# A change to a kernel

A Trainium2 kernel in raw Bass. Each change is traced through the code before it is run; then its result is given, and at the end why.

## The inputs

The reference program's inputs, by name, type and shape:

~~~text
x: float32 [32, 32, 512]
ctx_768: float32 [32, 257, 384]
mask_BxS2_bk0: bool [32, 257]
L0_xattn_ln_x_g: float32 [384]
L0_xattn_ln_x_b: float32 [384]
L0_xattn_ln_l_g: float32 [512]
L0_xattn_ln_l_b: float32 [512]
L0_xattn_qn_g: float32 [64]
L0_xattn_kn_g: float32 [64]
L0_xattn_Wq: float32 [512, 512]
L0_xattn_Wkv: float32 [1024, 384]
L0_xattn_Wlkv: float32 [1024, 512]
L0_xattn_Wo: float32 [512, 512]
L0_xattn_bo: float32 [512]
L0_attn_W: float32 [1536, 512]
L0_attn_b: float32 [1536]
L0_ffn_router_w: float32 [8, 512]
L0_ffn_lora_down: float32 [8, 16, 512]
L0_ffn_lora_up: float32 [8, 512, 16]
L1_xattn_Wq: float32 [512, 512]
L1_xattn_bq: float32 [512]
L1_xattn_Wk: float32 [384, 512]
L1_xattn_bk: float32 [512]
L1_xattn_Wv: float32 [384, 512]
L1_xattn_bv: float32 [512]
L1_xattn_Wo: float32 [512, 512]
L1_xattn_bo: float32 [512]
L1_attn_Wq1: float32 [512, 512]
L1_attn_Wk1: float32 [512, 512]
L1_attn_Wq2: float32 [512, 512]
L1_attn_Wk2: float32 [512, 512]
L1_attn_Wv: float32 [512, 512]
L1_attn_Wout: float32 [512, 512]
L1_ffn_router_w: float32 [8, 512]
L1_ffn_wg: float32 [8, 1024, 512]
L1_ffn_wu: float32 [8, 1024, 512]
L1_ffn_wd: float32 [8, 512, 1024]
~~~

## The kernel

This version passes the check below. Parts that the changes do not touch are left out, as marked.

~~~python
from contextlib import ExitStack
import numpy as np
import concourse.bass as bass
from concourse import mybir
F32, F16, BF16 = mybir.dt.float32, mybir.dt.float16, mybir.dt.bfloat16
U8, I32 = mybir.dt.uint8, mybir.dt.int32
ALU = mybir.AluOpType
ACT = mybir.ActivationFunctionType
AX = mybir.AxisListType
ds = bass.ds
P = 128
B, S, D = 32, 32, 512
SC, DC = 257, 384
CK, XK = D // P, DC // P
TOK = B * S
NT = TOK // P
BPT = P // S
FULL = SC - 1
KEYS = FULL + S + 1
# ... lines 20 to 31 left out
WAT = {}
# ... lines 33 to 47 left out
STARTS = {"kh0": 1, "kh1": 1, "vl_lo": 1, "hT0_lo": 1, "hT1_lo": 1, "vlat_out0": 16, "vlat_out1": 16,
          "c0_kh": 1, "c0_vlo": 1, "c0_ktlo": 1, "c0_ss": 1, "c0_olo": 2, "c0_exp": 2, "c0_kt": 1, "c0_pt": 1,
          "c0_z": 3, "c0_zlo": 1, "d_klo": 1, "d_vlo": 1, "d_z": 1, "d_exp": 1, "d_pt": 1,
          "e_mf": 2, "e_x": 1, "e_given": 1, "e_turned": 1, "e_down": 1}
class Signals:
    def __init__(self, nc, starts, stage):
        self.nc, self.made, self.starts, self.stage = nc, {}, starts, stage
    def begin(self, engine, *names):
        for name in names:
            engine.sem_inc(self[name], self.starts[name])
    def passed(self, engine, who):
        engine.sem_inc(self[f"{self.stage}_{who}_passed"], 1)
    def __getitem__(self, name):
# ... lines 61 to 72 stand in the diff
        self.stat, self.rstd, self.done = sig[name + "_stat"], sig[name + "_rstd"], sig[name + "_norm"]
        self.w = work
    def stats(self, dve, u, n, src, rows=P):
        st, mv, _ = self.w[u]
        dve.bn_stats(st[0:rows, :], src).then_inc(self.stat, 1)
        dve.wait_ge(self.stat, n * 3 + 1)
        self.sig.passed(dve, "dve")
        dve.bn_aggr(mv[0:rows, 0:2], st[0:rows, :]).then_inc(self.stat, 1)
        dve.wait_ge(self.stat, n * 3 + 2)
        dve.tensor_scalar(mv[0:rows, 2:3], mv[0:rows, 1:2], EPS, None, ALU.add).then_inc(self.stat, 1)
    def power(self, pool, u, n, half, rows=P):
        _, mv, rs = self.w[u]
        pool.wait_ge(self.stat, n * 3 + 3)
        pool.tensor_tensor(rs[0:rows, :], mv[0:rows, 2:3], half[0:rows, 0:1], ALU.pow).then_inc(self.rstd, 1)
    def scale(self, dve, u, n, src, y, rows=P):
        _, mv, rs = self.w[u]
        dve.wait_ge(self.rstd, n + 1)
        dve.tensor_scalar(y, src, mv[0:rows, 0:1], rs[0:rows, 0:1], ALU.subtract, ALU.mult).then_inc(self.done, 1)
# ... lines 91 to 94 left out
    nc.clear_and_free_semaphores(list(st["sig"].made.values()))
    nc.all_engine_barrier()
def perceiver(nc, d, out):
    ctx = ExitStack()
    with ctx:
        sb = lambda c, name, shape, dt=F32: c.enter_context(nc.sbuf_tensor(name, shape, dt))
        X = sb(ctx, "X", [P, NT, D])
        XT = sb(ctx, "XT", [P, 2, CK, TOK], F16)
        vecs = sb(ctx, "vecs", [P, VTOTAL])
        vecs16 = sb(ctx, "vecs16", [P, VTOTAL])
        ident = sb(ctx, "ident", [P, P])
        LG = sb(ctx, "LG", [P, NT, E1])
        mhalf = sb(ctx, "mhalf", [P, 8])
        work = [[sb(ctx, f"st{u}", [P, 6]), sb(ctx, f"mv{u}", [P, 4]), sb(ctx, f"rs{u}", [P, 1])] for u in range(2)]
        st = dict(nc=nc, d=d, out=out, sb=sb, X=X, XT=XT, LG=LG, vecs=vecs, vecs16=vecs16, ident=ident,
# ... lines 110 to 112 left out
        st["vrem1"] = nc.dram_tensor("vrem1", (B, 2 * D), F16, kind="Internal").ap()
        st["K1R"] = sb(ctx, "K1R", [P, 2, CK, B], F16)
# ... lines 115 to 126 left out
def load_weights(st, c, block, tag, first, cols, dst, base=0):
    nc, sig, d = st["nc"], st["sig"], st["d"]
# ... lines 129 to 132 left out
    def sync(sp):
        for n, (a, w) in enumerate(pieces):
            if n >= STAGES:
                sp.wait_ge(lo_done, n - STAGES + 1)
            sp.dma_start(ring[n % STAGES][:, 0:w], d["W"][:, first + a:first + a + w]).then_inc(came[n % STAGES], 16)
    def scalar(act):
        for n, (a, w) in enumerate(pieces):
            act.wait_ge(came[n % STAGES], 16 * (n // STAGES + 1))
            act.activation(dst[:, 0, base + a:base + a + w], ring[n % STAGES][:, 0:w], ACT.Copy, scale=WS).then_inc(hi_done, 1)
    def vector(dve):
        for n, (a, w) in enumerate(pieces):
            dve.wait_ge(came[n % STAGES], 16 * (n // STAGES + 1))
            dve.wait_ge(hi_done, n + 1)
            dve.scalar_tensor_tensor(dst[:, 1, base + a:base + a + w], ring[n % STAGES][:, 0:w], WS,
                                     dst[:, 0, base + a:base + a + w], ALU.mult, ALU.subtract).then_inc(lo_done, 1)
    return sync, scalar, vector, (lo_done, len(pieces))
def latents(st):
    nc, d, sig, sb = st["nc"], st["d"], st["sig"], st["sb"]
    X, XT, KL, KR, K1R = st["X"], st["XT"], st["KL"], st["KR"], st["K1R"]
    vecs, vecs16, ident, mhalf = st["vecs"], st["vecs16"], st["ident"], st["mhalf"]
    with ExitStack() as c:
        W = sb(c, "W1", [P, 2, CK * 3 * D], F16)
# ... lines 155 to 169 left out
        pT = [c.enter_context(nc.psum_tensor(f"pT{u}", [P, D], F32)) for u in range(2)]
        pQ, pK, pV = (c.enter_context(nc.psum_tensor(n, [P, D], F32)) for n in ("pQ", "pK", "pV"))
# ... lines 172 to 174 left out
        first = load_weights(st, kvc, block, "wlat", WAT["q0"], CK * 3 * D, W)
# ... lines 176 to 181 left out
        def _(sp):
# ... lines 183 to 201 left out
            sp.dma_start(st["vrem1"], vl[1][0:B, :, :].rearrange("p a n -> p (a n)")).then_inc(sig["vrem_out"], 16)
# ... lines 203 to 206 left out
        def _(pool):
            pool.memset(ident[:, :], 0.0).then_inc(sig["consts"], 1)
# ... lines 209 to 216 left out
            pool.tensor_scalar(rows[:, :, 0:FULL], mask8[:, :, 0:FULL], 1.0, -MASKED, ALU.subtract, ALU.mult).then_inc(sig["consts"], 1)
            pool.tensor_scalar(rows[:, :, KEYS - 1:KEYS], mask8[:, :, FULL:SC], 1.0, -MASKED, ALU.subtract, ALU.mult).then_inc(sig["consts"], 1)
# ... lines 219 to 247 left out
        def _(dve):
# ... lines 249 to 255 left out
            with dve.Fori(0, NT // 2) as pair_no:
# ... lines 257 to 266 left out
                for u in range(2):
# ... lines 268 to 275 left out
                    dve.tensor_tensor(LT[u][:, 1, :, :], z[u][:, :].rearrange("p (k n) -> p k n", k=CK),
                                      LT[u][:, 0, :, :], ALU.subtract).then_inc(sig["lat_lo"], 1)
                for u in range(2):
# ... lines 279 to 286 left out
                    for i, dst, g in ((0, XT, "qg"), (1, KL, "kg")):
                        dve.wait_ge(sig[f"hT{i}_hi"], t + 1)
                        dve.scalar_tensor_tensor(dst[:, 1, :, ds(t * P, P)], pH[i][:, :].rearrange("p (k n) -> p k n", k=CK),
                                                 vecs[:, VAT[g]:VAT[g] + 1], dst[:, 0, :, ds(t * P, P)],
                                                 ALU.mult, ALU.subtract).then_inc(sig[f"hT{i}_lo"], 1)
# ... lines 292 to 299 left out
            dve.tensor_tensor(LT[0][:, 1, 0:XK, 0:B], z[0][:, 0:XK * B].rearrange("p (k n) -> p k n", k=XK),
                              LT[0][:, 0, 0:XK, 0:B], ALU.subtract).then_inc(sig["lat_lo"], 1)
            dve.wait_ge(sig["lat_hi"], NT + 2)
            dve.tensor_tensor(remTh[:, 1, :, :], remT[:, :, :], remTh[:, 0, :, :], ALU.subtract).then_inc(sig["lat_lo"], 1)
# ... lines 304 to 315 left out
            for k in range(CK):
                dve.wait_ge(sig["k1r_hi"], CK)
                dve.scalar_tensor_tensor(K1R[:, 1, k, :], pH[0][:, k * B:(k + 1) * B],
                                         vecs16[:, VAT["bk1"] + k:VAT["bk1"] + k + 1], K1R[:, 0, k, :],
                                         ALU.add, ALU.subtract).then_inc(sig["k1r_lo"], 1)
# ... lines 321 to 422 left out
def cross0(st):
    nc, d, sig, sb = st["nc"], st["d"], st["sig"], st["sb"]
    XT, KL, KR, vecs, ident, mhalf = st["XT"], st["KL"], st["KR"], st["vecs"], st["ident"], st["mhalf"]
    W = st["W12"][:, :, :].rearrange("p a (k n) -> p a k n", k=XK)
    SCALE = HD0 ** -0.5
    with ExitStack() as c:
        cx = [sb(c, f"cx{u}", [P, 2, DC]) for u in range(2)]
        v3 = [sb(c, f"v3_{u}", [S + 1, 2, D], F16) for u in range(2)]
# ... lines 431 to 434 left out
        khat = [sb(c, f"khat{u}", [P, 2, CK, KEYS], F16) for u in range(2)]
        vb = [sb(c, f"vb{u}", [P, 2, 2, D], F16) for u in range(2)]
        qbd = [sb(c, f"qbd{u}", [P, 2, CK, P], F16) for u in range(2)]
        pr = sb(c, "probs", [P, 2, KEYS])
        mx, nm, rsum, rinv = (sb(c, n, [P, 2]) for n in ("cmx", "cnm", "crsum", "crinv"))
        PT = sb(c, "cPT", [P, 2, 2, 2, P], F16)
        PTt = sb(c, "cPTt", [S + 1, 2, 2, P], F16)
        ones = sb(c, "cones", [1, P], BF16)
        ps = lambda n, s: c.enter_context(nc.psum_tensor(n, s, F32))
        pT, pK, pV, pKT, pP, pO = (ps(n, [P, D]) for n in ("cpT", "cpK", "cpV", "cpKT", "cpP", "cpO"))
        pS = ps("cpS", [P, 2, 512])
# ... lines 446 to 448 left out
        def walk(eng, body, before=None, after=None):
# ... lines 450 to 514 left out
        def _(dve):
# ... lines 516 to 541 left out
            def key_low(q, u, i):
                dve.wait_ge(sig["c0_kthi"], q + 1)
                cols = slice(i * P, (i + 1) * P)
                dve.scalar_tensor_tensor(khat[u][:, 1, :, cols], pKT[:, :].rearrange("p (k n) -> p k n", k=CK),
                                         vecs[:, VAT["kg"]:VAT["kg"] + 1], khat[u][:, 0, :, cols], ALU.mult, ALU.subtract)\
                   .then_inc(sig["c0_ktlo"], 1)
            def gather(b, u):
                dve.tensor_copy(khat[u][:, :, :, FULL:FULL + S], KL[:, :, :, ds(b * S, S)]).then_inc(sig["c0_side"], 1)
                dve.tensor_copy(khat[u][:, :, :, KEYS - 1:KEYS], KR[:, :, :, ds(b, 1)]).then_inc(sig["c0_side"], 1)
                for j in range(2):
                    for k in range(2):
                        at = (2 * k + j) * S
                        dve.tensor_copy(qbd[u][j * HD0:(j + 1) * HD0, :, k::2, at:at + S],
                                        XT[j * HD0:(j + 1) * HD0, :, k::2, ds(b * S, S)]).then_inc(sig["c0_side"], 1)
            def softmax_max(b):
                dve.wait_ge(sig["c0_s"], b + 1)
                dve.tensor_reduce(mx[:, :], pS[:, :, 0:KEYS], AX.X, ALU.max).then_inc(sig["c0_mx"], 1)
                dve.wait_ge(sig["c0_mx"], b + 1)
                dve.tensor_scalar(nm[:, :], mx[:, :], -SCALE, None, ALU.mult).then_inc(sig["c0_nm"], 1)
            def softmax_scale(b):
                dve.wait_ge(sig["c0_exp"], 2 * b + 2 + STARTS["c0_exp"])
                dve.reciprocal(rinv[:, :], rsum[:, :]).then_inc(sig["c0_rinv"], 1)
                dve.wait_ge(sig["c0_rinv"], b + 1)
                for g in range(2):
                    dve.tensor_scalar(pr[:, g, :], pr[:, g, :], rinv[:, g:g + 1], None, ALU.mult).then_inc(sig["c0_pr"], 1)
            def probs_low(b):
                dve.wait_ge(sig["c0_pthi"], 2 * b + 2)
                dve.tensor_tensor(PT[:, 1, :, :, :].rearrange("p g i n -> p (g i n)"), pP[:, :],
                                  PT[:, 0, :, :, :].rearrange("p g i n -> p (g i n)"), ALU.subtract).then_inc(sig["c0_ptlo"], 1)
                dve.tensor_tensor(PTt[:, 1, :, :].rearrange("p g n -> p (g n)"), pO[0:S + 1, 0:2 * P],
                                  PTt[:, 0, :, :].rearrange("p g n -> p (g n)"), ALU.subtract).then_inc(sig["c0_ptlo"], 1)
            def out_low(b):
                dve.wait_ge(sig["c0_ohi"], 2 * b + 2)
                o = pO[:, 256:512].rearrange("p (k n) -> p k n", k=CK)
                for j in range(2):
                    rows = slice(j * HD0, (j + 1) * HD0)
                    dve.tensor_tensor(XT[rows, 1, :, ds(b * S, S)], o[rows, :, j * S:(j + 1) * S],
                                      XT[rows, 0, :, ds(b * S, S)], ALU.subtract).then_inc(sig["c0_olo"], 1)
# ... lines 580 to 615 left out
        def _(act):
# ... lines 617 to 636 left out
            def exps(b):
                act.wait_ge(sig["c0_nm"], b + 1)
                act.wait_ge(sig["c0_pt"], b + STARTS["c0_pt"])
                for g in range(2):
                    act.activation(pr[:, g, :], pS[:, g, 0:KEYS], ACT.Exp, bias=nm[:, g:g + 1], scale=SCALE,
                                   accum_out=rsum[:, g:g + 1]).then_inc(sig["c0_exp"], 1)
            def probs_high(b):
                act.wait_ge(sig["c0_pt"], b + 1 + STARTS["c0_pt"])
                act.activation(PT[:, 0, :, :, :].rearrange("p g i n -> p (g i n)"), pP[:, :], ACT.Copy).then_inc(sig["c0_pthi"], 1)
                act.activation(PTt[:, 0, :, :].rearrange("p g n -> p (g n)"), pO[0:S + 1, 0:2 * P], ACT.Copy)\
                   .then_inc(sig["c0_pthi"], 1)
            def out_high(b):
                act.wait_ge(sig["c0_o"], b + 1)
                o = pO[:, 256:512].rearrange("p (k n) -> p k n", k=CK)
                for j in range(2):
                    rows = slice(j * HD0, (j + 1) * HD0)
                    act.activation(XT[rows, 0, :, ds(b * S, S)], o[rows, :, j * S:(j + 1) * S], ACT.Copy)\
                       .then_inc(sig["c0_ohi"], 1)
# ... lines 655 to 677 left out
        def _(pe):
            sig.begin(pe, "c0_kt", "c0_pt")
            hl = lambda t, *ix: (t[(slice(None), 0, *ix)], t[(slice(None), 1, *ix)])
# ... lines 681 to 719 left out
            def outputs(b, u):
# ... lines 721 to 723 left out
                for k in range(CK):
                    g, h = k // 2, (2 * k) % 4
                    o = pO[:, 256 + k * 64:256 + (k + 1) * 64]
                    qs, fs = slice(h * S, (h + 2) * S), slice(k * P, (k + 1) * P)
# ... lines 728 to 795 left out
class Turn:
    def __init__(self, sig, name, ready, y, bank, LT, ident):
        self.sig, self.n, self.ready, self.y, self.bank, self.LT, self.ident = sig, name, ready, y, bank, LT, ident
    def turn(self, pe):
        def f(t, u):
            pe.wait_ge(self.ready, t + 1)
            for k in range(CK):
                i = pe.transpose(self.bank[u][:, k * P:(k + 1) * P], self.y[u][:, k * P:(k + 1) * P], self.ident[:, :])
            i.then_inc(self.sig[self.n + "_T"], 1)
# ... lines 805 to 809 left out
        def f(t, u):
            src, hi, _ = self.parts(t, u)
            act.wait_ge(self.sig[self.n + "_T"], t + 1)
            act.activation(hi, src, ACT.Copy).then_inc(self.sig[self.n + "_hi"], 1)
        return f
    def low(self, dve):
        def f(t, u):
            src, hi, lo = self.parts(t, u)
            dve.wait_ge(self.sig[self.n + "_hi"], t + 1)
            dve.tensor_tensor(lo, src, hi, ALU.subtract).then_inc(self.sig[self.n + "_lo"], 1)
        return f
def middle(st):
    nc, d, sig, sb = st["nc"], st["d"], st["sig"], st["sb"]
    X, XT, vecs16, ident, mhalf = st["X"], st["XT"], st["vecs16"], st["ident"], st["mhalf"]
    with ExitStack() as c:
        cols = WAT["q1"] + CK * D - WAT["o0"]
        W = sb(c, "W3", [P, 2, cols], F16)
        w3 = lambda n, m, k=CK: W[:, :, WAT[n] - WAT["o0"]:WAT[n] - WAT["o0"] + k * m].rearrange("p a (k n) -> p a k n", k=k)
        Wo, Wqkv, Wd, Wu, Wr, Wq1 = w3("o0", D), w3("qkv0", 3 * D), w3("down", P), w3("up", D, 1), w3("r0", E0), w3("q1", D)
        two = lambda n, s, dt=F32: [sb(c, f"mid_{n}{u}", s, dt) for u in range(2)]
# ... lines 830 to 844 left out
        load = load_weights(st, lc, block, "w3", WAT["o0"], cols, W)
# ... lines 846 to 849 left out
        hl = lambda t, *ix: (t[(slice(None), 0, *ix)], t[(slice(None), 1, *ix)])
# ... lines 851 to 858 left out
        def _(pool):
# ... lines 860 to 866 left out
            pool.affine_select(out=sel[:, :].rearrange("p (b s) -> p b s", b=BPT), in_=sel[:, :].rearrange("p (b s) -> p b s", b=BPT),
                               compare_op=ALU.not_equal, fill=1.0, base=0,
                               pattern=[[-S, BPT], [0, S]], channel_multiplier=1).then_inc(sig["m_const"], 1)
            by_pairs(pool, [lambda t, u, n=n: n.power(pool, u, t, mhalf) for n in (na, nb, nq)])
        @block.vector
        def _(dve):
# ... lines 873 to 883 left out
            def qk_low(t, u):
                for n, (dst, b, nm) in enumerate(((qT, bB, "m_q"), (kT, bC, "m_k"))):
                    dve.wait_ge(sig[nm + "_hi"], CK * t + CK)
                    for k in range(CK):
                        dve.scalar_tensor_tensor(dst[u][:, 1, k, :], b[u][:, k * P:(k + 1) * P], bias("bqk0", n * CK + k),
                                                 dst[u][:, 0, k, :], ALU.add, ALU.subtract).then_inc(sig[nm + "_lo"], 1)
# ... lines 890 to 892 left out
            def value_low(t, u):
                dve.wait_ge(sig["m_v_hi"], t + 1)
                dve.tensor_tensor(v[u][:, 1, :], zt[u][:, :], v[u][:, 0, :], ALU.subtract).then_inc(sig["m_v_lo"], 1)
            def soft(t, u):
# ... lines 897 to 900 left out
                dve.wait_ge(sig["m_sc"], BPT * t + BPT)
# ... lines 902 to 904 left out
            def soft_low(t, u):
                dve.wait_ge(sig["m_ex"], t + 1)
                dve.reciprocal(rs[u][:, 1:2], rs[u][:, 0:1]).then_inc(sig["m_an"], 1)
                dve.wait_ge(sig["m_an"], 2 * t + 1)
                dve.tensor_scalar(ex[u][:, :], ex[u][:, :], rs[u][:, 1:2], None, ALU.mult).then_inc(sig["m_an"], 1)
                dve.wait_ge(sig["m_a_hi"], BPT * t + BPT)
                for g in range(BPT):
                    r = slice(g * S, (g + 1) * S)
                    dve.tensor_tensor(aB[u][r, 1, r], ex[u][r, :], aB[u][r, 0, r], ALU.subtract).then_inc(sig["m_a_lo"], 1)
# ... lines 914 to 934 left out
            def down_low(t, u):
                dve.wait_ge(sig["m_d_hi"], t + 1)
                dve.tensor_tensor(dT[u][:, 1, :], bT[u][:, 0:P], dT[u][:, 0, :], ALU.subtract).then_inc(sig["m_d_lo"], 1)
# ... lines 938 to 945 left out
            def q1_low(t, u):
                dve.wait_ge(sig["m_q1_hi"], CK * t + CK)
                for k in range(CK):
                    dst = XT[:, :, k, ds(t * P, P)]
                    dve.scalar_tensor_tensor(dst[:, 1, :], bC[u][:, k * P:(k + 1) * P], bias("bq1", k), dst[:, 0, :],
                                             ALU.add, ALU.subtract).then_inc(sig["m_q1_lo"], 1)
# ... lines 952 to 962 left out
        def _(act):
# ... lines 964 to 971 left out
            def value_high(t, u):
                act.wait_ge(sig["m_vz"], t + 1)
                act.activation(v[u][:, 0, :], zt[u][:, :], ACT.Copy).then_inc(sig["m_v_hi"], 1)
# ... lines 975 to 978 left out
            def soft_high(t, u):
                act.wait_ge(sig["m_an"], 2 * t + 2)
                for g in range(BPT):
                    r = slice(g * S, (g + 1) * S)
                    act.activation(aB[u][r, 0, r], ex[u][r, :], ACT.Copy).then_inc(sig["m_a_hi"], 1)
# ... lines 984 to 986 left out
            def down_high(t, u):
                act.wait_ge(sig["m_dT"], t + 1)
                act.activation(dT[u][:, 0, :], bT[u][:, 0:P], ACT.Copy).then_inc(sig["m_d_hi"], 1)
            def q1_high(t, u):
                act.wait_ge(sig["m_q1"], t + 1)
                for k in range(CK):
                    act.activation(XT[:, 0, k, ds(t * P, P)], bC[u][:, k * P:(k + 1) * P], ACT.Identity,
# ... lines 994 to 1000 left out
        def _(pe):
            pe.wait_ge(*load[3])
            pe.wait_ge(sig["m_const"], 6)
            def rows_times(dst, left, w, at, n=D):
                for k in range(CK):
                    i = product(pe, dst, left(k), (w[:, 0, k, at:at + n], w[:, 1, k, at:at + n]), k == 0, k == CK - 1)
                return i
            def out_proj(t, u):
                rows_times(bA[u][:, :], lambda k: hl(XT, k, ds(t * P, P)), Wo, 0).then_inc(sig["m_o"], 1)
            def qkv(t, u):
                pe.wait_ge(sig["m_ta_lo"], t + 1)
                for dst, at in ((bB, 0), (bC, D)):
                    for m in range(CK):
                        for k in range(CK):
                            a = at + m * P
                            i = product(pe, dst[u][:, m * P:(m + 1) * P], (Wqkv[:, 0, k, a:a + P], Wqkv[:, 1, k, a:a + P]),
                                        hl(LT[u], k), k == 0, k == CK - 1)
                i.then_inc(sig["m_qk"], 1)
                rows_times(bA[u][:, :], lambda k: hl(LT[u], k), Wqkv, 2 * D).then_inc(sig["m_v"], 1)
            def scores(t, u):
                pe.wait_ge(sig["m_q_lo"], CK * t + CK)
                pe.wait_ge(sig["m_k_lo"], CK * t + CK)
                for k in range(CK):
                    i = product(pe, bT[u][:, 0:P], hl(kT[u], k), hl(qT[u], k), k == 0, k == CK - 1)
                i.then_inc(sig["m_s"], 1)
            def attend(t, u):
                pe.wait_ge(sig["m_a_lo"], BPT * t + BPT)
                pe.wait_ge(sig["m_v_lo"], t + 1)
                product(pe, bA[u][:, :], hl(aB[u]), hl(v[u])).then_inc(sig["m_ao"], 1)
            def lora_down(t, u):
                pe.wait_ge(sig["m_tb_lo"], t + 1)
                rows_times(bB[u][:, 0:8], lambda k: hl(LT[u], k), Wr, 0, 8).then_inc(sig["m_lg"], 1)
                rows_times(bA[u][:, 0:P], lambda k: hl(LT[u], k), Wd, 0, P).then_inc(sig["m_dn"], 1)
# ... lines 1034 to 1036 left out
            def turn_down(t, u):
                pe.wait_ge(sig["m_dg"], t + 1)
                pe.transpose(bT[u][:, 0:P], dg[u][:, :], ident[:, :]).then_inc(sig["m_dT"], 1)
            def lora_up(t, u):
                pe.wait_ge(sig["m_d_lo"], t + 1)
                product(pe, bB[u][:, :], hl(dT[u]), hl(Wu, 0)).then_inc(sig["m_up"], 1)
            def queries(t, u):
                pe.wait_ge(sig["m_tq_lo"], t + 1)
                for m in range(CK):
                    for k in range(CK):
                        a = m * P
                        i = product(pe, bC[u][:, m * P:(m + 1) * P], (Wq1[:, 0, k, a:a + P], Wq1[:, 1, k, a:a + P]),
                                    hl(LT[u], k), k == 0, k == CK - 1)
# ... lines 1050 to 1057 left out
def walk(eng, body, before=None, after=None):
# ... lines 1059 to 1064 left out
    body(B - 1, 1, True, False)
    if after:
        after()
def cross1(st):
    nc, d, sig, sb = st["nc"], st["d"], st["sig"], st["sb"]
    XT, K1R, vecs, vecs16, ident = st["XT"], st["K1R"], st["vecs"], st["vecs16"], st["ident"]
    SCALE = HD1 ** -0.5 / (WS * WS)
    G = CK
    with ExitStack() as c:
        W = sb(c, "W4", [P, 2, 2 * XK * D], F16)
# ... lines 1075 to 1081 stand in the diff
        qbd = [sb(c, f"dq{u}", [P, 2, CK, P], F16) for u in range(2)]
# ... lines 1083 to 1089 stand in the diff
        pV, pO, pS = ps("dpV", [P, D]), ps("dpO", [P, G, P]), ps("dpS", [P, G, 512])
        block = c.enter_context(nc.Block())
        lc = c.enter_context(ExitStack())
        load = load_weights(st, lc, block, "w4", WAT["k1"], 2 * XK * D, W)
        hl = lambda t, *ix: (t[(slice(None), 0, *ix)], t[(slice(None), 1, *ix)])
        @block.sync
        def _(sp):
            def context(b, u, wait):
                if wait:
                    sp.wait_ge(sig["d_xlo"], b - 1)
                sp.dma_start(xT[u][:, :, :], d["ctxT"][ds(b, 1), :, :, :].rearrange("a p k n -> p (a k) n"))\
                  .then_inc(sig[f"d_x{u}"], 16)
# ... lines 1102 to 1114 stand in the diff
                tail(i * 2 + 2, 0, True)
                context(i * 2 + 4, 0, True)
                tail(i * 2 + 3, 1, True)
            context(B - 1, 1, True)
            tail(B - 2, 0, True)
            tail(B - 1, 1, True)
        @block.gpsimd
# ... lines 1122 to 1131 stand in the diff
        @block.vector
        def _(dve):
            sig.begin(dve, "d_klo", "d_vlo", "d_z")
            load[2](dve)
            dve.wait_ge(sig["d_const"], 2)
            def high(b, u):
                dve.wait_ge(sig[f"d_x{u}"], 8 * b + (16 - 8 * u))
# ... lines 1139 to 1146 stand in the diff
                                             vecs16[:, VAT["bk1"] + m:VAT["bk1"] + m + 1], khat[u][:, 0, m, 0:FULL],
                                             ALU.add, ALU.subtract).then_inc(sig["d_klo"], 1)
            def value_low(q, u, i):
# ... lines 1150 to 1175 stand in the diff
                    r = slice(j * S, (j + 1) * S)
                    dve.tensor_tensor(zo[r, :, :], pO[r, :, r],
                                      vecs[r, VAT["bv1"]:VAT["bv1"] + CK].unsqueeze(2).broadcast_to([S, CK, S]), ALU.add)\
                       .then_inc(sig["d_z"], 1)
            def out_low(b):
                dve.wait_ge(sig["d_ohi"], b + 1)
                dst = XT[:, :, :, ds(b * S, S)]
                dve.tensor_tensor(dst[:, 1, :, :], zo[:, :, :], dst[:, 0, :, :], ALU.subtract).then_inc(sig["d_olo"], 1)
            def body(b, u, prev, nxt):
                if prev:
# ... lines 1186 to 1210 stand in the diff
                        act.wait_ge(sig["d_k"], 2 * b + m // 2 + 1)
                    act.activation(khat[u][:, 0, m, 0:FULL], pK[m // 2][:, (m % 2) * FULL:(m % 2 + 1) * FULL], ACT.Identity,
                                   bias=vecs16[:, VAT["bk1"] + m:VAT["bk1"] + m + 1]).then_inc(sig["d_khi"], 1)
# ... lines 1214 to 1245 stand in the diff
            sig.begin(pe, "d_pt")
            pe.wait_ge(*load[3])
            def keys(b, u):
                pe.wait_ge(sig["d_xlo"], b + 1)
                for m in range(CK):
                    if m % 2 == 0:
                        pe.wait_ge(sig["d_klo"], (CK * b - CK + m + 2 if not isinstance(b, int) or b else 0) + STARTS["d_klo"])
                    for k in range(XK):
                        i = product(pe, pK[m // 2][:, (m % 2) * FULL:(m % 2 + 1) * FULL], hl(Wk, k, slice(m * P, (m + 1) * P)),
                                    hl(LT[u], k), k == 0, k == XK - 1)
                    if m % 2:
                        i.then_inc(sig["d_k"], 1)
            def values(q, u, i):
                pe.wait_ge(sig["d_vlo"], q + STARTS["d_vlo"])
                for k in range(XK):
                    m = product(pe, pV[:, :], hl(LT[u], k, slice(i * P, (i + 1) * P)), hl(Wv, k), k == 0, k == XK - 1)
# ... lines 1262 to 1291 stand in the diff
                    scores(b - 1, 1 - u)
                keys(b, u)
                values(2 * b, u, 0)
                if prev:
                    turn_probs(b - 1)
                values(2 * b + 1, u, 1)
                if prev:
                    outputs(b - 1, 1 - u)
            def after():
                scores(B - 1, (B - 1) % 2)
# ... lines 1302 to 1304 left out
def poly(st):
    nc, d, sig, sb = st["nc"], st["d"], st["sig"], st["sb"]
    X, XT, XR, ident, mhalf, LG = st["X"], st["XT"], st["XR"], st["ident"], st["mhalf"], st["LG"]
    MATS = 4
    with ExitStack() as c:
        cols = WAT["r1"] + CK * E1 - WAT["o1"]
        W = sb(c, "W5", [P, 2, cols], F16)
# ... lines 1312 to 1314 left out
        two = lambda n, s, dt=F32: [sb(c, f"pl_{n}{u}", s, dt) for u in range(2)]
# ... lines 1316 to 1320 left out
        t1, pf = two("t1", [P, BPT, P]), two("pf", [P, BPT, P])
# ... lines 1322 to 1327 left out
        load = load_weights(st, lc, block, "w5", WAT["o1"], cols, W)
        na, ne = Norm(sig, "p_a", st["work"]), Norm(sig, "p_e", st["work"])
        ta = Turn(sig, "p_ta", na.done, y, bT, LT, ident)
        te = Turn(sig, "p_te", ne.done, y, bT, lambda t, u: XT[:, :, :, ds(t * P, P)], ident)
        hl = lambda t, *ix: (t[(slice(None), 0, *ix)], t[(slice(None), 1, *ix)])
        tile = lambda t: X[:, ds(t, 1), :].rearrange("p a n -> p (a n)")
# ... lines 1334 to 1336 left out
        def _(sp):
            sp.dma_start(rows[:, :], d["rows"][2:3, :].broadcast_to([P, D])).then_inc(sig["p_in"], 16)
            sp.dma_start(rot[:, :], d["rot"]).then_inc(sig["p_in"], 16)
            load[0](sp)
        @block.gpsimd
        def _(pool):
# ... lines 1343 to 1347 left out
            m4 = mask[:, :].rearrange("p (b s) -> p b s", b=BPT)
            pool.affine_select(out=m4, in_=m4, compare_op=ALU.is_ge, fill=0.0, base=0,
                               pattern=[[-S, BPT], [0, S]], channel_multiplier=1).then_inc(sig["p_const"], 1)
            def rotate(m):
                def f(t, u):
                    pool.wait_ge(sig[f"p_rb{m}"], 2 * t + 2)
                    if m:
                        pool.wait_ge(sig[f"p_mT{m - 1}"], t + 1)
                    pool.tensor_tensor(rr[u][:, :], ra[u][:, :], rb[u][:, :], ALU.add).then_inc(sig[f"p_rr{m}"], 1)
                return f
            def pattern_low(g):
                def f(t, u):
                    pool.wait_ge(sig[f"p_pathi{g}"], t + 1)
                    ps = pat[u][:, :, g * BPT:(g + 1) * BPT, :]
                    pool.tensor_tensor(ps[:, 1, :, :], pf[u][:, :, :], ps[:, 0, :, :], ALU.subtract).then_inc(sig[f"p_patlo{g}"], 1)
                return f
            def rows_low(t, u):
                pool.wait_ge(sig["p_xrhi"], t + 1)
                sig.passed(pool, "pool")
                dst = XR[:, ds(t, 1), :, :].rearrange("p a h n -> p (a h) n")
                pool.tensor_tensor(dst[:, 1, :], y[u][:, :], dst[:, 0, :], ALU.subtract).then_inc(sig["p_xrlo"], 1)
# ... lines 1369 to 1371 left out
        def _(dve):
            load[2](dve)
# ... lines 1374 to 1385 left out
                def f(t, u):
                    dve.wait_ge(sig[f"p_m{m}"], t + 1)
                    if m:
                        dve.wait_ge(sig[f"p_rr{m - 1}"], t + 1)
                    x = heads(src[u])
                    tab = lambda a, n: rot[:, a:a + n].unsqueeze(1).broadcast_to([P, H1, n])
                    dve.tensor_tensor(heads(ra[u][:, :]), x, tab(0, HD1), ALU.mult).then_inc(sig[f"p_ra{m}"], 1)
                    dve.tensor_tensor(heads(rb[u][:, :])[:, :, 0:H], x[:, :, H:HD1], tab(HD1, H), ALU.mult).then_inc(sig[f"p_rb{m}"], 1)
                    dve.wait_ge(sig[f"p_ra{m}"], t + 1)
                    dve.tensor_tensor(heads(rb[u][:, :])[:, :, H:HD1], x[:, :, 0:H], tab(HD1 + H, H), ALU.mult).then_inc(sig[f"p_rb{m}"], 1)
                return f
            def mat_low(m):
                def f(t, u):
                    dve.wait_ge(sig[f"p_mhi{m}"], t + 1)
                    dve.tensor_tensor(mT[m][u][:, 1, :, :], bT[u].rearrange("p (k n) -> p k n", k=CK), mT[m][u][:, 0, :, :],
                                      ALU.subtract).then_inc(sig[f"p_mlo{m}"], 1)
                return f
            def value_low(t, u):
                dve.wait_ge(sig["p_vhi"], t + 1)
                dve.scalar_tensor_tensor(v[u][:, 1, :], bA[u], 1.0 / WS, v[u][:, 0, :], ALU.mult, ALU.subtract).then_inc(sig["p_vlo"], 1)
            def pattern(g):
                def f(t, u):
                    dve.wait_ge(sig[f"p_s{g // 2}"], t + 1)
                    at = (g % 2) * 2 * P
                    if g:
                        dve.wait_ge(sig[f"p_patlo{g - 1}"], t + 1)
                    dve.tensor_tensor(t1[u][:, :, :], banks[u][:, :, at:at + P],
                                      mask[:, :].unsqueeze(1).broadcast_to([P, BPT, P]), ALU.mult).then_inc(sig[f"p_t{g}"], 1)
                    dve.wait_ge(sig[f"p_t{g}"], t + 1)
                    dve.tensor_tensor(pf[u][:, :, :], banks[u][:, :, at + P:at + 2 * P], t1[u][:, :, :], ALU.mult)\
                       .then_inc(sig[f"p_pf{g}"], 1)
                return f
            def out_low(t, u):
                dve.wait_ge(sig["p_yhi"], t + 1)
                dve.tensor_tensor(yT[u][:, 1, :, :], bA[u].rearrange("p (k n) -> p k n", k=CK), yT[u][:, 0, :, :],
                                  ALU.subtract).then_inc(sig["p_ylo"], 1)
# ... lines 1422 to 1437 left out
        def _(act):
            load[1](act)
            act.wait_ge(sig["p_const"], 3)
            def value_high(t, u):
                act.wait_ge(sig["p_v"], t + 1)
                act.activation(v[u][:, 0, :], bA[u], ACT.Copy, scale=1.0 / WS).then_inc(sig["p_vhi"], 1)
            def mat_high(m):
                def f(t, u):
                    act.wait_ge(sig[f"p_mT{m}"], t + 1)
                    act.activation(mT[m][u][:, 0, :, :], bT[u].rearrange("p (k n) -> p k n", k=CK), ACT.Copy).then_inc(sig[f"p_mhi{m}"], 1)
                return f
            def pattern_high(g):
                def f(t, u):
                    act.wait_ge(sig[f"p_pf{g}"], t + 1)
                    act.activation(pat[u][:, 0, g * BPT:(g + 1) * BPT, :], pf[u][:, :, :], ACT.Copy).then_inc(sig[f"p_pathi{g}"], 1)
                return f
            def out_high(t, u):
                act.wait_ge(sig["p_y"], t + 1)
                act.activation(yT[u][:, 0, :, :], bA[u].rearrange("p (k n) -> p k n", k=CK), ACT.Copy).then_inc(sig["p_yhi"], 1)
            def rows_high(t, u):
                act.wait_ge(ne.done, t + 1)
                act.activation(XR[:, ds(t, 1), 0, :].rearrange("p a n -> p (a n)"), y[u][:, :], ACT.Copy).then_inc(sig["p_xrhi"], 1)
# ... lines 1460 to 1462 left out
        def _(pe):
            pe.wait_ge(*load[3])
# ... lines 1465 to 1468 left out
            def out_proj(t, u):
                rows_times(bA[u], lambda k: hl(XT, k, ds(t * P, P)), Wo).then_inc(sig["p_o"], 1)
            def project(m):
                dst = (bB, bC)[m % 2]
                def f(t, u):
                    if m == 0:
                        pe.wait_ge(sig["p_ta_lo"], t + 1)
                    if m >= 2:
                        pe.wait_ge(sig[f"p_rb{m - 2}"], 2 * t + 2)
                    rows_times(dst[u], lambda k: hl(LT[u], k), Wm[m]).then_inc(sig[f"p_m{m}"], 1)
                return f
            def values(t, u):
                rows_times(bA[u], lambda k: hl(LT[u], k), Wv).then_inc(sig["p_v"], 1)
            def turn_mat(m):
                def f(t, u):
                    pe.wait_ge(sig[f"p_rr{m}"], t + 1)
                    if m:
                        pe.wait_ge(sig[f"p_mlo{m - 1}"], t + 1)
                    for k in range(CK):
                        i = pe.transpose(bT[u][:, k * P:(k + 1) * P], rr[u][:, k * P:(k + 1) * P], ident[:, :])
                    i.then_inc(sig[f"p_mT{m}"], 1)
                return f
            def scores(r):
                def f(t, u):
                    if r == 0:
                        pe.wait_ge(sig["p_mlo3"], t + 1)
                        pe.wait_ge(sig["p_vlo"], t + 1)
                        pe.wait_ge(sig["p_rb3"], 2 * t + 2)
                    else:
                        pe.wait_ge(sig["p_pf1"], t + 1)
                    for g in (0, 1):
                        for s in range(2):
                            q, k = mT[2 * s][u], mT[2 * s + 1][u]
                            at = (2 * g + s) * P
                            for j in range(BPT):
                                h = slice(j * HD1, (j + 1) * HD1)
                                i = product(pe, banks[u][:, j, at:at + P], (k[h, 0, 2 * r + g, :], k[h, 1, 2 * r + g, :]),
                                            (q[h, 0, 2 * r + g, :], q[h, 1, 2 * r + g, :]))
                    i.then_inc(sig[f"p_s{r}"], 1)
# ... lines 1508 to 1517 left out
            def out_proj2(t, u):
                pe.wait_ge(sig["p_ylo"], t + 1)
                rows_times(bB[u], lambda k: hl(yT[u], k), Wout).then_inc(sig["p_out"], 1)
            def route(t, u):
                pe.wait_ge(sig["p_te_lo"], t + 1)
                rows_times(bC[u][:, 0:E1], lambda k: hl(XT, k, ds(t * P, P)), Wr, E1).then_inc(sig["p_lg"], 1)
            by_pairs(pe, [out_proj, ta.turn(pe), project(0), values, project(1), turn_mat(0), project(2), turn_mat(1), project(3),
                          turn_mat(2), turn_mat(3), scores(0), scores(1), attend, out_proj2, te.turn(pe), route])
def experts(st):
    nc, d, sig, sb = st["nc"], st["d"], st["sig"], st["sb"]
    X, XR, LG, ident = st["X"], st["XR"], st["LG"], st["ident"]
# ... lines 1529 to 1534 left out
    with ExitStack() as c:
# ... lines 1536 to 1540 left out
        before16, ones16, ident16 = (sb(c, f"e_{n}", [P, P], F16) for n in ("before", "ones", "ident"))
# ... lines 1542 to 1549 left out
        ps = lambda n, s=(P, 512), dt=F32: c.enter_context(nc.psum_tensor(n, list(s), dt))
# ... lines 1551 to 1555 left out
        hl = lambda t, *ix: (t[(slice(None), 0, *ix)], t[(slice(None), 1, *ix)])
# ... lines 1557 to 1581 left out
        def _(sp):
            def load(e, first):
# ... lines 1584 to 1802 left out
    both = np.concatenate([cos, cos, sin, -sin], axis=1) / np.float32(WS)
# ... lines 1804 to 1848 left out
~~~

## The check

Each version is built for the chip and then run in the instruction-level simulator with its race detector on. The run must end, and the outputs must be finite and agree with the reference within bounds. A version can fail by a data race, a semaphore race, a deadlock, NaN or inf, wrong values, a read of memory that it has not written, or a refusal by the build. The simulator fills memory that was never written with NaN and refuses most reads of bytes that still belong to an earlier tile.

## Change 1, to the kernel above

~~~diff
--- before.py
+++ after.py
@@ -61,12 +61,12 @@
         if name not in self.made:
             self.made[name] = self.nc.alloc_semaphore(name)
         return self.made[name]
-def product(pe, out, left, right, first=True, last=True):
+def product(pe, out, left, right, first=True, last=True, shared=False):
     lh, ll = left
     rh, rl = right
-    pe.matmul(out, lh, rh, start=first, stop=False)
-    pe.matmul(out, lh, rl, start=False, stop=False)
-    return pe.matmul(out, ll, rh, start=False, stop=last)
+    pe.matmul(out, lh, rh, start=first, stop=False, skip_group_check=shared)
+    pe.matmul(out, lh, rl, start=False, stop=False, skip_group_check=shared)
+    return pe.matmul(out, ll, rh, start=False, stop=last, skip_group_check=shared)
 class Norm:
     def __init__(self, sig, name, work):
         self.sig = sig
@@ -1075,7 +1075,7 @@
         Wk = W[:, :, 0:XK * D].rearrange("p a (k n) -> p a k n", k=XK)
         Wv = W[:, :, XK * D:].rearrange("p a (k n) -> p a k n", k=XK)
         xT = [sb(c, f"dx{u}", [P, XK, FULL]) for u in range(2)]
-        v3 = [sb(c, f"dv3_{u}", [1, 2, D], F16) for u in range(2)]
+        v3 = [sb(c, f"dv3_{u}", [G, 2, D], F16) for u in range(2)]
         LT = [sb(c, f"dLT{u}", [P, 2, XK, FULL], F16) for u in range(2)]
         khat = [sb(c, f"dk{u}", [P, 2, CK, SC], F16) for u in range(2)]
         vb = [sb(c, f"dvb{u}", [P, 2, 2, D], F16) for u in range(2)]
@@ -1083,7 +1083,7 @@
         pr = sb(c, "dpr", [P, G, SC])
         mx, nm, rsum, rinv = (sb(c, n, [P, G]) for n in ("dmx", "dnm", "drsum", "drinv"))
         PT = sb(c, "dPT", [P, 2, G, 2 * P], F16)
-        PTt = sb(c, "dPTt", [1, 2, G, P], F16)
+        PTt = sb(c, "dPTt", [G, 2, P], F16)
         zo = sb(c, "dzo", [P, CK, S])
         ps = lambda n, s: c.enter_context(nc.psum_tensor(n, s, F32))
         pK = [ps(f"dpK{j}", [P, D]) for j in range(2)]
@@ -1102,13 +1102,16 @@
             def tail(b, u, wait):
                 if wait:
                     sp.wait_ge(sig["d_o"], b - 1)
-                sp.dma_start(v3[u][:, :, :], st["vrem1"][ds(b, 1), :].rearrange("p (a n) -> p a n", a=2))\
-                  .then_inc(sig[f"d_v3_{u}"], 16)
+                row = st["vrem1"][ds(b, 1), :].rearrange("p (a n) -> p a n", a=2)
+                for g in range(G):
+                    fs = slice(g * P, (g + 1) * P)
+                    sp.dma_start(v3[u][g:g + 1, :, fs], row[:, :, fs]).then_inc(sig[f"d_v3_{u}"], 16)
             context(0, 0, False)
             context(1, 1, False)
+            load[0](sp)
+            sp.wait_ge(sig["d_const"], 4)
             tail(0, 0, False)
             tail(1, 1, False)
-            load[0](sp)
             context(2, 0, True)
             with sp.Fori(0, (B - 4) // 2) as i:
                 context(i * 2 + 3, 1, True)
@@ -1122,10 +1125,18 @@
         def _(pool):
             for u in range(2):
                 pool.memset(qbd[u][:, :, :, :], 0.0).then_inc(sig["d_const"], 1)
+            for u in range(2):
+                pool.memset(v3[u][:, :, :], 0.0).then_inc(sig["d_const"], 1)
+            pool.wait_ge(sig["d_const"], 4)
             def low(b, u):
                 pool.wait_ge(sig["d_xhi"], b + 1)
                 pool.tensor_tensor(LT[u][:, 1, :, :], xT[u][:, :, :], LT[u][:, 0, :, :], ALU.subtract).then_inc(sig["d_xlo"], 1)
+            def gather_key(b, u):
+                if not isinstance(b, int) or b >= 2:
+                    pool.wait_ge(sig["d_s"], b - 1)
+                pool.tensor_copy(khat[u][:, :, :, FULL:SC], K1R[:, :, :, ds(b, 1)]).then_inc(sig["d_kr"], 1)
             def body(b, u, prev, nxt):
+                gather_key(b, u)
                 if nxt:
                     low(b + 1, 1 - u)
             walk(pool, body, lambda: low(0, 0))
@@ -1139,8 +1150,8 @@
                 if not isinstance(b, int) or b >= 2:
                     dve.wait_ge(sig["d_v"], 2 * b - 2)
                 dve.tensor_copy(LT[u][:, 0, :, :], xT[u][:, :, :]).then_inc(sig["d_xhi"], 1)
-            def key_low(b, u):
-                for m in range(CK):
+            def key_low(b, u, half):
+                for m in (2 * half, 2 * half + 1):
                     if m % 2 == 0:
                         dve.wait_ge(sig["d_khi"], CK * b + m + 2)
                     dve.scalar_tensor_tensor(khat[u][:, 1, m, 0:FULL], pK[m // 2][:, (m % 2) * FULL:(m % 2 + 1) * FULL],
@@ -1150,26 +1161,24 @@
                 dve.wait_ge(sig["d_vhi"], q + 1)
                 dve.scalar_tensor_tensor(vb[u][:, i, 1, :], pV[:, :], 1.0 / WS, vb[u][:, i, 0, :], ALU.mult, ALU.subtract)\
                    .then_inc(sig["d_vlo"], 1)
-            def gather(b, u):
-                dve.tensor_copy(khat[u][:, :, :, FULL:SC], K1R[:, :, :, ds(b, 1)]).then_inc(sig["d_side"], 1)
-                for j in range(BPT):
-                    r = slice(j * S, (j + 1) * S)
-                    dve.tensor_copy(qbd[u][r, :, :, r], XT[r, :, :, ds(b * S, S)]).then_inc(sig["d_side"], 1)
             def softmax_max(b):
                 dve.wait_ge(sig["d_s"], b + 1)
                 dve.tensor_reduce(mx[:, :], pS[:, :, 0:SC], AX.X, ALU.max).then_inc(sig["d_mx"], 1)
                 dve.wait_ge(sig["d_mx"], b + 1)
                 dve.tensor_scalar(nm[:, :], mx[:, :], -SCALE, None, ALU.mult).then_inc(sig["d_nm"], 1)
-            def softmax_scale(b):
-                dve.wait_ge(sig["d_exp"], G * b + G + STARTS["d_exp"])
-                dve.reciprocal(rinv[:, :], rsum[:, :]).then_inc(sig["d_rinv"], 1)
-                dve.wait_ge(sig["d_rinv"], b + 1)
-                for g in range(G):
+            def softmax_scale(b, half):
+                dve.wait_ge(sig["d_exp"], G * b + 2 * half + 2 + STARTS["d_exp"])
+                gs = slice(2 * half, 2 * half + 2)
+                dve.reciprocal(rinv[:, gs], rsum[:, gs]).then_inc(sig["d_rinv"], 1)
+                dve.wait_ge(sig["d_rinv"], 2 * b + half + 1)
+                for g in (2 * half, 2 * half + 1):
                     dve.tensor_scalar(pr[:, g, :], pr[:, g, :], rinv[:, g:g + 1], None, ALU.mult).then_inc(sig["d_pr"], 1)
-            def probs_low(b):
-                dve.wait_ge(sig["d_pthi"], 2 * b + 2)
-                dve.tensor_tensor(PT[:, 1, :, :], pS[:, :, 0:2 * P], PT[:, 0, :, :], ALU.subtract).then_inc(sig["d_ptlo"], 1)
-                dve.tensor_tensor(PTt[:, 1, :, :], pS[0:1, :, 2 * P:3 * P], PTt[:, 0, :, :], ALU.subtract).then_inc(sig["d_ptlo"], 1)
+            def probs_low(b, half):
+                gs = slice(2 * half, 2 * half + 2)
+                dve.wait_ge(sig["d_pthi"], 3 * b + 1 + 2 * half)
+                dve.tensor_tensor(PT[:, 1, gs, :], pS[:, gs, 0:2 * P], PT[:, 0, gs, :], ALU.subtract).then_inc(sig["d_ptlo"], 1)
+                if half:
+                    dve.tensor_tensor(PTt[:, 1, :], pS[0:G, G - 1, 2 * P:3 * P], PTt[:, 0, :], ALU.subtract).then_inc(sig["d_ptlo"], 1)
             def out_sum(b):
                 dve.wait_ge(sig["d_o"], b + 1)
                 for j in range(BPT):
@@ -1186,25 +1195,33 @@
                     softmax_max(b - 1)
                 if nxt:
                     high(b + 1, 1 - u)
-                key_low(b, u)
-                gather(b, u)
-                if prev:
-                    softmax_scale(b - 1)
+                if prev:
+                    softmax_scale(b - 1, 0)
+                    softmax_scale(b - 1, 1)
+                key_low(b, u, 0)
+                key_low(b, u, 1)
                 value_low(2 * b, u, 0)
                 if prev:
-                    probs_low(b - 1)
+                    probs_low(b - 1, 0)
+                    probs_low(b - 1, 1)
                 value_low(2 * b + 1, u, 1)
                 if prev:
                     out_sum(b - 1)
                     out_low(b - 1)
             def after():
-                for f in (softmax_max, softmax_scale, probs_low, out_sum, out_low):
-                    f(B - 1)
+                softmax_max(B - 1)
+                for half in range(2):
+                    softmax_scale(B - 1, half)
+                for half in range(2):
+                    probs_low(B - 1, half)
+                out_sum(B - 1)
+                out_low(B - 1)
             walk(dve, body, lambda: high(0, 0), after)
         @block.scalar
         def _(act):
             sig.begin(act, "d_exp")
             load[1](act)
+            act.wait_ge(sig["d_const"], 4)
             def key_high(b, u):
                 for m in range(CK):
                     if m % 2 == 0:
@@ -1214,32 +1231,45 @@
             def value_high(q, u, i):
                 act.wait_ge(sig["d_v"], q + 1)
                 act.activation(vb[u][:, i, 0, :], pV[:, :], ACT.Copy, scale=1.0 / WS).then_inc(sig["d_vhi"], 1)
+            def gather(b, u):
+                for j in range(BPT):
+                    r = slice(j * S, (j + 1) * S)
+                    act.activation(qbd[u][r, :, :, r], XT[r, :, :, ds(b * S, S)], ACT.Copy).then_inc(sig["d_side"], 1)
             def exps(b):
                 act.wait_ge(sig["d_nm"], b + 1)
-                act.wait_ge(sig["d_pt"], b + STARTS["d_pt"])
+                act.wait_ge(sig["d_pt"], 2 * b + STARTS["d_pt"])
                 for g in range(G):
                     act.activation(pr[:, g, :], pS[:, g, 0:SC], ACT.Exp, bias=nm[:, g:g + 1], scale=SCALE,
                                    accum_out=rsum[:, g:g + 1]).then_inc(sig["d_exp"], 1)
-            def probs_high(b):
-                act.wait_ge(sig["d_pt"], b + 1 + STARTS["d_pt"])
-                act.activation(PT[:, 0, :, :], pS[:, :, 0:2 * P], ACT.Copy).then_inc(sig["d_pthi"], 1)
-                act.activation(PTt[:, 0, :, :], pS[0:1, :, 2 * P:3 * P], ACT.Copy).then_inc(sig["d_pthi"], 1)
+            def probs_high(b, half):
+                act.wait_ge(sig["d_pt"], 2 * b + half + 1 + STARTS["d_pt"])
+                gs = slice(2 * half, 2 * half + 2)
+                act.activation(PT[:, 0, gs, :], pS[:, gs, 0:2 * P], ACT.Copy).then_inc(sig["d_pthi"], 1)
+                if half:
+                    act.activation(PTt[:, 0, :], pS[0:G, G - 1, 2 * P:3 * P], ACT.Copy).then_inc(sig["d_pthi"], 1)
             def out_high(b):
                 act.wait_ge(sig["d_z"], BPT * b + BPT + STARTS["d_z"])
+                sig.passed(act, "act")
                 act.activation(XT[:, 0, :, ds(b * S, S)], zo[:, :, :], ACT.Copy).then_inc(sig["d_ohi"], 1)
             def body(b, u, prev, nxt):
                 if prev:
                     exps(b - 1)
                 key_high(b, u)
+                if not isinstance(b, int) or b >= 2:
+                    act.wait_ge(sig["d_s"], b - 1)
                 value_high(2 * b, u, 0)
-                if prev:
-                    probs_high(b - 1)
+                gather(b, u)
+                if prev:
+                    probs_high(b - 1, 0)
+                    probs_high(b - 1, 1)
                 value_high(2 * b + 1, u, 1)
                 if prev:
                     out_high(b - 1)
             def after():
-                for f in (exps, probs_high, out_high):
-                    f(B - 1)
+                exps(B - 1)
+                probs_high(B - 1, 0)
+                probs_high(B - 1, 1)
+                out_high(B - 1)
             walk(act, body, None, after)
         @block.tensor
         def _(pe):
@@ -1262,30 +1292,36 @@
                 m.then_inc(sig["d_v"], 1)
             def scores(b, u):
                 pe.wait_ge(sig["d_klo"], CK * b + CK + STARTS["d_klo"])
-                pe.wait_ge(sig["d_side"], (BPT + 1) * (b + 1))
+                pe.wait_ge(sig["d_side"], BPT * (b + 1))
+                pe.wait_ge(sig["d_kr"], b + 1)
                 if not isinstance(b, int) or b:
-                    pe.wait_ge(sig["d_ptlo"], 2 * b)
+                    pe.wait_ge(sig["d_ptlo"], 3 * b)
                 for g in range(G):
                     i = product(pe, pS[:, g, 0:SC], hl(qbd[u], g), hl(khat[u], g))
                 i.then_inc(sig["d_s"], 1)
             def turn_probs(b):
-                pe.wait_ge(sig["d_pr"], G * b + G)
-                for g in range(G):
-                    for i in range(2):
-                        pe.transpose(pS[:, g, i * P:(i + 1) * P], pr[:, g, i * P:(i + 1) * P], ident[:, :])
-                    t = pe.transpose(pS[0:1, g, 2 * P:3 * P], pr[:, g, FULL:SC], ident[:, :])
-                t.then_inc(sig["d_pt"], 1)
+                for half in range(2):
+                    pe.wait_ge(sig["d_pr"], G * b + 2 * half + 2)
+                    for g in (2 * half, 2 * half + 1):
+                        for i in range(2):
+                            t = pe.transpose(pS[:, g, i * P:(i + 1) * P], pr[:, g, i * P:(i + 1) * P], ident[:, :])
+                    if half:
+                        t = pe.transpose(pS[0:G, G - 1, 2 * P:3 * P], pr[:, :, FULL], ident[:, :])
+                    t.then_inc(sig["d_pt"], 1)
             def outputs(b, u):
-                pe.wait_ge(sig["d_ptlo"], 2 * b + 2)
                 pe.wait_ge(sig["d_vlo"], 2 * b + 2 + STARTS["d_vlo"])
                 pe.wait_ge(sig["d_z"], BPT * b + STARTS["d_z"])
-                pe.wait_ge(sig[f"d_v3_{u}"], 8 * b + (16 - 8 * u))
+                pe.wait_ge(sig[f"d_v3_{u}"], 32 * b + (64 - 32 * u))
                 for g in range(G):
+                    if g % 2 == 0:
+                        pe.wait_ge(sig["d_ptlo"], 3 * b + 1 + g)
                     fs = slice(g * P, (g + 1) * P)
                     for i in range(2):
                         cs = slice(i * P, (i + 1) * P)
-                        product(pe, pO[:, g, :], (vb[u][:, i, 0, fs], vb[u][:, i, 1, fs]), hl(PT, g, cs), i == 0, False)
-                    m = product(pe, pO[:, g, :], (v3[u][:, 0, fs], v3[u][:, 1, fs]), hl(PTt, g), False, True)
+                        product(pe, pO[:, g, :], (vb[u][:, i, 0, fs], vb[u][:, i, 1, fs]), hl(PT, g, cs), g == 0 and i == 0, False, True)
+                for g in range(G):
+                    fs = slice(g * P, (g + 1) * P)
+                    m = product(pe, pO[:, g, :], (v3[u][:, 0, fs], v3[u][:, 1, fs]), (PTt[:, 0, :], PTt[:, 1, :]), False, g == G - 1, True)
                 m.then_inc(sig["d_o"], 1)
             def body(b, u, prev, nxt):
                 if prev:
~~~

### Trace

1. The hunks, in order.
- `product` gains `shared`, passed as `skip_group_check`.
- `v3` grows from 1 to `G`=4 partitions. `PTt` becomes `[G, 2, P]`.
- SP `tail`: four DMAs per b into diagonal blocks of `v3`, after `load[0]` and a `d_const` wait of 4.
- Pool: memsets of `v3`, and `gather_key` into `khat[..., FULL:SC]` with `d_kr`.
- DVE: `gather` removed; `key_low`, `softmax_scale` and `probs_low` split in halves; scaling now precedes `key_low`.
- ACT: `gather` of `qbd` on `d_side`, split `probs_high`, new `d_const` and `d_s` waits, a `passed`.
- PE: new counts, one joint tail transpose into `pS[0:G, G-1, 256:384]`, and one accumulation start for the whole `pO` bank.

2. Is the tail algebra right? Row g of `v3` holds only columns `g*128:(g+1)*128`; the rest is zero. `product(v3[:, fs], PTt)` contracts 4 rows, so for block g only row g contributes: v3[g, fs] times PTt[g, :]. The transpose takes `pr[:, :, FULL]`, shape [128,4] with step 257 elements, and gives [4,128], whose row g is the last key's probability for g. That matches the four K=1 products removed.

3. Who writes all bytes of `v3` before PE reads them? Pool memsets both buffers (`d_const` 3 and 4) and SP waits for 4 before `tail(0)`. Each tail then writes [1,2,128] from `row[:, :, fs]`. Four increments of 16 give 64 per b. The wait `32*b + (64-32*u)` gives b=0: 64, b=1: 64, b=2: 128, b=3: 128, b=31: 1024 (16 tails of 64). Four DMAs share a semaphore, but each wait asks for the full total. `tail(2)` waits `d_o`≥1, so `outputs(0)`, which had passed its 64, is complete. No later increment can fill an earlier wait, and overwriting `v3[0]` is ordered too.

4. Does moving `load[0](sp)` earlier block anything? It waits on `lo_done` from DVE's `load[2]`, fed by ACT's `load[1]`. Neither needs a tail or `d_const` first; ACT's new wait comes after `load[1]`. Pool's memsets have no waits ahead of them. DVE's wait of 2 now sees up to 4 increments, all from Pool in sequence, and DVE no longer writes `qbd`, so nothing rests on it.

5. `gather_key`: may it overwrite `khat[u]` while PE reads it? It waits `d_s`≥b-1, meaning `scores(b-2)` is complete, the last reader of that buffer. For b=0 and 1 there is none. PE `scores(b)` waits `d_kr`≥b+1. ACT and DVE write columns 0:256 only, Pool column 256. Could Pool stall `low(b+1)` into a cycle? `scores(b-2)` sits in PE body b-1 and needs `d_kr`=b-1, already produced in Pool body b-2. It does not need `low(b+1)`. No cycle.

6. ACT `gather(b)` writes `qbd[u][r, :, :, r]`, [32,2,4,32], from XT of the same shape, starting at partitions 0/32/64/96; f16 to f16 by Copy goes through fp32 without loss. Off-diagonal zeros come from the memset, covered by `d_const`≥4. WAR against `scores(b-2)`: the added `d_s`≥b-1. Four increments per b match `BPT*(b+1)`. XT column block b is overwritten by `out_high(b)`, later on ACT, and `out_low(b)` waits `d_ohi`≥b+1. The Trainium skill's page on VectorE warns that same-engine read-after-write needs a semaphore; here the same-engine pair is write-after-read, and the wait on `d_z` between covers it.

7. Softmax halves. `d_exp` waits are 4b+3 and 4b+5 with the start of 1: two and four exps. `d_rinv` is 2b+1, 2b+2. `d_pr` reaches 4b+2, 4b+4, as PE waits. While PE transposes into banks 0 and 1 of `pS`, ACT may still read banks 2 and 3; each `pS[:, g]` is 512 fp32, one bank, so no collision. ACT writes `rsum[:, 2:4]` while DVE reads 0:2, disjoint. The next `exps` waits on `d_nm`, issued on DVE after all scaling, and `d_pt`≥2b+1, all transposes of b-1.

8. Transposed probabilities. `d_pt` per b: 2. b=0: `probs_high` waits 2 and 3; b=31: 64 and 65. `d_pthi` per b: 1 then 2 more; DVE waits 3b+1 and 3b+3. `d_ptlo` likewise; PE waits 3b+1 at g=0 and 3b+3 at g=2, and `scores(b)` waits 3b. ACT or DVE on banks 0,1 while PE writes 2,3 is separate, and DVE's second half waits for ACT's last copy. Is `PT` overwritten under `outputs(b-1)`? The overwrite waits for `turn_probs(b)`, after `outputs(b-1)` in PE order, and matmuls complete in program order.

9. `pO` accumulation. Four blocks of 128 fp32 fill one 2 KiB bank. The Trainium skill's PSUM page says a starting matmul clears the bits over the whole bank and quadrants written, and later ones overwrite where clear. Only g=0, i=0 starts; g=1..3 first writes find clear bits and overwrite, then i=1 and the tail accumulate. Had each g kept its start, the later tail round would have overwritten blocks 0 to 2; g=1..3 do not start, so sums survive. Reuse waits `d_z`≥4b+1, i.e. `out_sum(b-1)` done. The blocks 0 to 2 never get a `stop` of their own; the shared flag skips the group check in every product on this bank. How the builder treats the flag beyond its name is not printed.

10. Deadlock by order, body b=2. DVE: `softmax_max(1)` needs `scores(1)`; `high(3)` needs `d_v`≥4, from body 1; scaling needs `exps(1)`, first on ACT; `key_low(2)` needs `key_high(2)`, next on ACT. ACT `value_high(4)` needs `values(4)`; `gather(2)` then `probs_high(1)` needs `turn_probs(1)`, needing only `d_pr`. PE `values(5)` needs `value_low(4)`, on DVE before `probs_low(1)`. All forward. The final `after` repeats the order without keys and ends: `outputs(31)` waits `d_ptlo` 94 and 96, and 96 increments exist. Lines of `walk` are left out, but its visible last call is consistent.

11. Operands: `PTt` low takes PSUM and SBUF inputs both from partition 0, writing [4,128]. Pool touches SBUF only. `PTt` shrinks, and `v3` uses the same bytes per partition.

12. Forecast: no fault is found. The riskiest access is the interleaved accumulation in `pO`, closed by `g == 0 and i == 0` as the sole start; next, `qbd` written on ACT, closed by `act.wait_ge(sig["d_s"], b - 1)`. Residual risk lies in the group check and the race detector.

Verdict before the run: it passes the check (chance of passing: 82 in 100).

### Result

The version passed the check. It also gave the right result on a Trainium2 chip.

## Why change 1 passed

A near version failed with a data race:

~~~text
RaceCondition: Serialization hazard (Pool instruction with Q7 core 2 reading SBUF partitions 32-47 then Pool instruction with Q7 core 0 reading SBUF partitions 32-47): the earlier instruction is Pool instruction #326 and engine Pool is only synchronized with Pool instructions through #324 when the current instruction issues; two Q7 cores both reading, or both writing, the same 16 SBUF partitions at the same time can corrupt data and hang the Pool engine (seen on trn2 hardware). Make the Pool engine wait for the earlier instruction's completion before it issues the current one.
Earlier instruction:
[cut]
~~~

From that version to this one (the hunks that bear on the fault; 3 others are left out):

~~~diff
--- before.py
+++ after.py
@@ -1132,13 +1132,10 @@
                 pool.wait_ge(sig["d_xhi"], b + 1)
                 pool.tensor_tensor(LT[u][:, 1, :, :], xT[u][:, :, :], LT[u][:, 0, :, :], ALU.subtract).then_inc(sig["d_xlo"], 1)
-            def gather(b, u):
+            def gather_key(b, u):
                 if not isinstance(b, int) or b >= 2:
                     pool.wait_ge(sig["d_s"], b - 1)
-                pool.tensor_copy(khat[u][:, :, :, FULL:SC], K1R[:, :, :, ds(b, 1)]).then_inc(sig["d_side"], 1)
-                for j in range(BPT):
-                    r = slice(j * S, (j + 1) * S)
-                    pool.tensor_copy(qbd[u][r, :, :, r], XT[r, :, :, ds(b * S, S)]).then_inc(sig["d_side"], 1)
+                pool.tensor_copy(khat[u][:, :, :, FULL:SC], K1R[:, :, :, ds(b, 1)]).then_inc(sig["d_kr"], 1)
             def body(b, u, prev, nxt):
-                gather(b, u)
+                gather_key(b, u)
                 if nxt:
                     low(b + 1, 1 - u)
@@ -1225,4 +1222,5 @@
             sig.begin(act, "d_exp")
             load[1](act)
+            act.wait_ge(sig["d_const"], 4)
             def key_high(b, u):
                 for m in range(CK):
@@ -1234,4 +1232,8 @@
                 act.wait_ge(sig["d_v"], q + 1)
                 act.activation(vb[u][:, i, 0, :], pV[:, :], ACT.Copy, scale=1.0 / WS).then_inc(sig["d_vhi"], 1)
+            def gather(b, u):
+                for j in range(BPT):
+                    r = slice(j * S, (j + 1) * S)
+                    act.activation(qbd[u][r, :, :, r], XT[r, :, :, ds(b * S, S)], ACT.Copy).then_inc(sig["d_side"], 1)
             def exps(b):
                 act.wait_ge(sig["d_nm"], b + 1)
@@ -1253,5 +1256,8 @@
                     exps(b - 1)
                 key_high(b, u)
+                if not isinstance(b, int) or b >= 2:
+                    act.wait_ge(sig["d_s"], b - 1)
                 value_high(2 * b, u, 0)
+                gather(b, u)
                 if prev:
                     probs_high(b - 1, 0)
@@ -1287,5 +1293,6 @@
             def scores(b, u):
                 pe.wait_ge(sig["d_klo"], CK * b + CK + STARTS["d_klo"])
-                pe.wait_ge(sig["d_side"], (BPT + 1) * (b + 1))
+                pe.wait_ge(sig["d_side"], BPT * (b + 1))
+                pe.wait_ge(sig["d_kr"], b + 1)
                 if not isinstance(b, int) or b:
                     pe.wait_ge(sig["d_ptlo"], 3 * b)
~~~

The riskiest change is the move of the old DVE `gather` off DVE. The near version put all of it on Pool: a copy into `khat[u][:, :, :, FULL:SC]`, which starts at partition 0, then four copies `qbd[u][r, :, :, r]` starting at 0, 32, 64 and 96. The message gives the rule: two Q7 cores reading the same 16 partitions, with the earlier instruction not waited for, is a hazard. Cores count from the operand's start partition, so core 2 of a start-0 instruction has partitions 32-47, and core 0 of a start-32 copy has the same ones. The pair is likely the `K1R` read of the `khat` copy (#326) and the `j=1` copy reading `XT[r, ...]`; the `j=0` copy spans only 0-31 and cannot be the core-2 party. Pool was synchronized only through #324.

This version keeps on Pool only operands that start at partition 0: the memsets, `low` and `gather_key`. A given partition therefore always belongs to one core. The four `qbd` copies are now `act.activation(qbd[u][r, :, :, r], ...)` on ACT, which has no Q7 cores. The signals split to match: `d_side` counts `BPT * (b + 1)`, `d_kr` counts `b + 1`, and PE waits on both. ACT's `act.wait_ge(sig["d_s"], b - 1)` guards reuse of `qbd`.

The trace in hindsight. Steps 5 and 6 carried the forecast for the moved copies: `d_kr`, `d_side` and the `d_s` wait recount correctly. The forecast did not rest on the real danger, though. Step 11 says only that Pool touches SBUF, and no step compares the start partitions of neighbouring Pool instructions, which is what failed in the near version. The recounts of `d_v3` (64 to 1024), `d_pt` (64, 65) and `d_ptlo` (94, 96) hold. Step 9 left open how the builder treats `skip_group_check`, and step 12 the race detector; the pass settles both for this version. Step 10 relied partly on the left-out lines of `walk`.

To carry over. When copies move to Pool, list the start partitions of the Pool operands: full-height instructions and those starting at 32, 64 or 96 give the same 16 partitions to different Q7 cores, so where both read or both write them they need a completion wait or an explicit drain between them, or another engine.
